# A change to a kernel

A Trainium2 kernel in raw Bass. Each change is traced through the code before it is run; then its result is given, and at the end why.

## The inputs

From the reference program:

~~~python
kernel_name = 'mk_prb_d2_jaxref_r8_184e05'
~~~

The reference program's inputs, by name, type and shape:

~~~text
L0_attn_h_t: float32 [8, 1024, 128]
L0_attn_W_DQ: float32 [128, 32]
L0_attn_b_DQ: float32 [32]
L0_attn_W_UQ: float32 [32, 1024]
L0_attn_b_UQ: float32 [1024]
L0_attn_W_DKV: float32 [128, 32]
L0_attn_b_DKV: float32 [32]
L0_attn_W_UK: float32 [32, 1024]
L0_attn_b_UK: float32 [1024]
L0_attn_W_UV: float32 [32, 1024]
L0_attn_b_UV: float32 [1024]
L0_attn_W_QR: float32 [32, 256]
L0_attn_b_QR: float32 [256]
L0_attn_W_KR: float32 [128, 32]
L0_attn_b_KR: float32 [32]
L0_attn_W_O: float32 [1024, 128]
L0_attn_b_O: float32 [128]
L0_ffn_router_w: float32 [8, 128]
L0_ffn_w_gate: float32 [8, 256, 128]
L0_ffn_w_up: float32 [8, 256, 128]
L0_ffn_w_down: float32 [8, 128, 256]
L1_attn_qkv_w: float32 [384, 128]
L1_attn_qkv_b: float32 [384]
L1_attn_proj_w: float32 [128, 128]
L1_attn_proj_b: float32 [128]
L1_ffn_router_weight: float32 [8, 128]
L1_ffn_router_bias: float32 [8]
L1_ffn_gate_up_proj: float32 [8, 512, 128]
L1_ffn_gate_up_proj_bias: float32 [8, 512]
L1_ffn_down_proj: float32 [8, 128, 256]
L1_ffn_down_proj_bias: float32 [8, 128]
~~~

## The kernel

This version passes the check below. Parts that the changes do not touch are left out, as marked.

~~~python
from contextlib import ExitStack
import numpy as np
import concourse.bass as bass
from concourse import mybir
F32 = mybir.dt.float32
F32R = mybir.dt.float32r
ALU = mybir.AluOpType
ACT = mybir.ActivationFunctionType
X = mybir.AxisListType.X
P = 128
BATCH = 8
SEQ = 1024
NT = SEQ // P
D = 128
BANK = 512
HALVES = SEQ // BANK
HQ = P // 2
STRIPS = slice(0, HQ), slice(HQ, P)
LN_EPS = 1e-5
H0, DK, DC, DR = 8, 128, 32, 32
KD = DC + DR
SCALE = 1.0 / float(np.sqrt(DK + DR))
QUAD = P // DC
QUADS = H0 // QUAD
GROUPS = QUADS * NT
TILES = GROUPS * QUAD
T_LAG = 2
QUERY_LEAD = 1
QUAD_STEPS = QUERY_LEAD + NT * QUAD
TAIL_STEPS = 8
PERIOD = QUAD_STEPS + TAIL_STEPS
INV_LAG = 1
VALUES_LAG = 3
SCALES_LAG = 6
SCALED_LAG = 7
OUTPUT_STEPS = (PERIOD + QUAD_STEPS + 1, PERIOD + QUAD_STEPS + 3, PERIOD + QUAD_STEPS + 7)
OUTPUT_TILES = (range(0, 4), range(4, NT - 1), range(NT - 1, NT))
EARLY_APPLY = range(0, 3)
LATE_APPLY = range(3, NT - 1)
PLACES_STEP = QUERY_LEAD + QUAD - 1 + SCALED_LAG
PLACES_STEPS = 8
ROUTER_EXP_STEPS = (6, 14)
COMBINE_STEP = PERIOD + 16
NORM_STATS = 8
NORM_VAR = 13
NORM_APPLY = 17
NEXT_STEP = PERIOD + QUAD_STEPS + 2
NEXT_TOKENS_STEP = PERIOD + QUAD_STEPS + 6
NEXT_KEYS = 29
H1, D1 = 16, 8
EPS1 = 1e-6
E, F = 8, 256
FH = F // P
UNITS = E * FH * HALVES
JITTER2 = 0.02
TOP_K = 4
ALPHA, LIMIT = 1.702, 7.0
MINUS_INF = -3.0e38
EARLY_UNITS = 4
FLOW_SIGMOID = 2
SIGMOID_UNIT = 3
FLOW_SUMS = 4
FLOW_WEIGHTS = (4, 5, 6, 7, 8, 9)
FLOW_BIAS = 22
FLOW_SUMS2 = 12
FLOW_CONSERVED = (11, 12, 13, 14)
FLOW_ALLOC = 15
FLOW_VALUES = 16
FLOW_KV = 20
FLOW_OUT = 22
FLOW_HEADS = 25
FLOW_PROJ = 28
DOWN_LAG = 4
DVE_STEPS = 61
DVE_STEPS_BEFORE = 2
GATE_SLOTS = 4
UNITS_EACH = FH * HALVES
CHUNKS = E * FH
CHUNK_SLOTS = 4
CHUNK = 2 * 2 * P
BLOCKS = (2 * SEQ + E * (P - 1)) // P
ROWS = BLOCKS * P
BLOCK_GROUPS = -(-BLOCKS // 4)
TRANSPOSE_LAG = 2
BLOCK_DOWN_LAG = 4
GATHERS = 4
LATE_BLOCK = 9
PREP_FIRST = 1 + NT + BLOCKS
def group_blocks(q):
    return range(4 * q, min(4 * q + 4, BLOCKS))
def tile_of(w):
    quad, s = divmod(w, PERIOD)
    if not 0 <= quad < QUADS or not QUERY_LEAD <= s < QUAD_STEPS:
        return None
    return quad * NT * QUAD + s - QUERY_LEAD
def heads_of(w):
    quad, s = divmod(w, PERIOD)
    if not 0 <= quad < QUADS or s > 2:
        return ()
    return [(quad * QUAD, quad * QUAD + 1), (quad * QUAD + 2,), (quad * QUAD + 3,)][s]
def group_at(w, lag):
    t = tile_of(w - lag)
    return t // QUAD if t is not None and t % QUAD == QUAD - 1 else None
class Signal:
    def __init__(self, sem, per, start):
        self.sem, self.per, self.start = sem, per, start
    def at(self, b, k):
        return k if b is None else b.times(self.per) + (self.start + k)
class Sequence:
    def __init__(self, index):
        self.index = index
    def times(self, n):
        return self.index * n
def two_layer_kernel(nc, ins, out):
    with ExitStack() as ctx:
        def sb(name, shape, dt=F32):
            return ctx.enter_context(nc.sbuf_tensor(name, shape, dt))
        def signal(name, per=0, start=0):
            return Signal(ctx.enter_context(nc.semaphore(name)), per, start)
        x_in = sb("x_in", [P, NT, D])
        x_mid = sb("x_mid", [P, NT, D])
        xT_first = sb("xT_first", [P, SEQ])
        stats = sb("stats", [P, NT, 6])
        mean_var = sb("mean_var", [P, NT, 2])
        var_eps = sb("var_eps", [P, NT])
        rstd = sb("rstd", [P, NT])
        spare = sb("spare", [P, 2])
        minus_half = sb("minus_half", [P, NT])
        keys = sb("keys", [P, 2, BANK], F32R)
        q_parts = sb("q_parts", [P, QUAD, 2, SEQ], F32R)
        probs = sb("probs", [P, 3, SEQ])
        probsT = sb("probsT", [P, 2 * QUAD, SEQ])
        latent = sb("latent", [P, NT, DC])
        neg_max = sb("neg_max", [P, 4])
        row_sum = sb("row_sum", [P, 2, QUAD])
        inv_sum = sb("inv_sum", [P, 2, QUAD])
        out_room = sb("out_room", [P, BANK])
        scale_sb = out_room[:, 0:2 * P].rearrange("p (a b) -> p a b", a=2)
        o_latent = sb("o_latent", [P, QUADS, NT, P])
        q_flat = q_parts[:, :, :, :].rearrange("p a b c -> p (a b c)")
        x_high, x_low = q_flat[:, 4 * SEQ:5 * SEQ], q_flat[:, 5 * SEQ:6 * SEQ]
        w_split = sb("w_split", [P, CHUNK_SLOTS, 2, 2 * P], F32R)
        w_parts = nc.dram_tensor("w_parts", (CHUNKS, P, CHUNK), F32, kind="Internal").ap()
# ... lines 144 to 153 left out
        def heads(x):
            return x.rearrange("p n (h d) -> p n h d", d=D1)
        def per_head(x):
            return x.rearrange("p (n h) -> p n h", n=NT).unsqueeze(3).to_broadcast([P, NT, H1, D1])
# ... lines 158 to 173 left out
        gate_rows = nc.dram_tensor("gate_rows", (E, SEQ), F32, kind="Internal").ap()
# ... lines 175 to 189 left out
        x_norm = [x_norm_first[:, :, :], probs[:, 2, :].rearrange("p (n d) -> p n d", d=D)]
# ... lines 191 to 199 left out
        before = sb("before", [P, P])
# ... lines 201 to 203 left out
        x_rows = nc.dram_tensor("x_rows", (ROWS, D), F32, kind="Internal").ap()
        y_rows = nc.dram_tensor("y_rows", (ROWS, D), F32, kind="Internal").ap()
# ... lines 206 to 211 left out
        earlier = sb("earlier", [P, E, E])
# ... lines 213 to 234 left out
        def prep(parts, *shape):
            n = int(np.prod(shape))
            v = room[0:parts, take[0]:take[0] + n]
            take[0] += n
            return v.rearrange("p (a b) -> p a b", a=shape[0]) if len(shape) > 1 else v
        uq_T = prep(P, H0, DC + 1)
        uk_T = prep(P, H0, DC)
        uv_T = prep(P, H0, DC)
        wo_heads = prep(P, H0, D)
        b_uv = prep(P, H0)
        dq_T = prep(DC, D)
        b_dq1 = prep(DC + 1, 1)
        q_rope = prep(DC + 1, H0, DR)
        absorbed = prep(DC + 1, H0, P)
        b_o_in = prep(P, D)
        ps = ctx.enter_context(nc.psum_tensor("ps", [P, 8, BANK], F32))
        def turn_bank(t, c):
            return 4 + (2 * t + c) % 3
        def half_turned(t, c):
            return ps[:, turn_bank(t, c), :].rearrange("p (k q) -> p k q", k=NT)
        def half_of(t, c):
            return probsT[:, t % (2 * QUAD), :].rearrange("p (k q) -> p k q", k=NT)[:, :, c * HQ:(c + 1) * HQ]
        def banks(a, n=2):
            return ps[:, a:a + n, :].rearrange("p a b -> p (a b)")
        early_in = signal("early_in")
        late_in = signal("late_in")
        pool_consts = signal("pool_consts")
        prep_mm = signal("prep_mm")
        prep_sb = signal("prep_sb")
        prep_act = signal("prep_act")
        x_loaded = signal("x_loaded", 16, start=16)
        x_taken = signal("x_taken", 1)
        y_stored = signal("y_stored", 16, start=1)
        dve_step = signal("dve_step", DVE_STEPS, start=DVE_STEPS_BEFORE)
        var_ready = signal("var_ready", 3, start=1)
        rstd_ready = signal("rstd_ready", 3, start=1)
        norm_ready = signal("norm_ready", 2 * NT, start=NT)
        normT_ready = signal("normT_ready", 4, start=2)
        xT_ready = signal("xT_ready", 4, start=2)
        k_proj = signal("k_proj", 1, start=1)
        keys_high = signal("keys_high", 2, start=2)
        keys_ready = signal("keys_ready", 2, start=2)
        latent_mm = signal("latent_mm", 1, start=1)
        latent_ready = signal("latent_ready", 1, start=1)
        logits_taken = signal("logits_taken", 1, start=1)
        q_proj = signal("q_proj", H0)
        q_high = signal("q_high", H0)
        q_ready = signal("q_ready", H0)
        scores_ready = signal("scores_ready", TILES)
        max_ready = signal("max_ready", TILES)
        exp_done = signal("exp_done", TILES)
        pT_low = signal("pT_low", TILES)
# ... lines 287 to 379 left out
        EARLY = 16 * (len(early) + len(early_rows))
        LATE = 16 * (len(late) + len(late_rows))
        block = ctx.enter_context(nc.Block())
        @block.sync
        def _(sp):
# ... lines 385 to 406 left out
            def load_chunk(f):
                f %= CHUNKS
                sp.dma_start(w_split[:, f % CHUNK_SLOTS, :, :].rearrange("p h c -> p (h c)").bitcast(F32), w_parts[f, :, :]
                             ).then_inc(w_loaded[f % CHUNK_SLOTS].sem, 16)
            for f in range(CHUNK_SLOTS):
                load_chunk(f)
            for index in range(BATCH):
                b = Sequence(index)
                sp.wait_ge(norm_ready.sem, norm_ready.at(b, 0))
                sp.wait_ge(x_taken.sem, x_taken.at(b, 1))
                sp.dma_start(x_in[:, :, :], ins["x"][bass.ds((index + 1) % BATCH, 1), :, :].rearrange("a (n p) d -> p (a n) d", p=P)
# ... lines 418 to 429 left out
                def load_row(e):
                    if e >= GATE_SLOTS:
                        sp.wait_ge(h_ready.sem, h_ready.at(b, (e - GATE_SLOTS + 1) * UNITS_EACH))
                    sp.dma_start(gate_bc[:, e % GATE_SLOTS, :], gate_rows[e, :].partition_broadcast(P)
                                 ).then_inc(rows_ready[e % GATE_SLOTS].sem, 16)
# ... lines 435 to 446 left out
        def _(pool):
# ... lines 448 to 451 left out
            nc.gpsimd.memset(earlier[:, :, :], 1.0).then_inc(pool_consts.sem, 1)
            pool.wait_ge(pool_consts.sem, 5)
            nc.gpsimd.affine_select(out=ident[:, :], in_=ident[:, :], compare_op=ALU.not_equal, fill=1.0, base=0,
                                    pattern=[[-1, P]], channel_multiplier=1).then_inc(pool_consts.sem, 1)
            nc.gpsimd.affine_select(out=same_head[:, :, :], in_=same_head[:, :, :], compare_op=ALU.is_ge, fill=0.0,
                                    base=0, pattern=[[-D1, H1], [0, D1]], channel_multiplier=1
                                    ).then_inc(pool_consts.sem, 1)
            pool.wait_ge(pool_consts.sem, 7)
            nc.gpsimd.affine_select(out=same_head[:, :, :], in_=same_head[:, :, :], compare_op=ALU.is_ge, fill=0.0,
                                    base=D1 - 1, pattern=[[D1, H1], [0, D1]], channel_multiplier=-1
# ... lines 462 to 465 left out
            nc.gpsimd.memset(before[:, :], 1.0).then_inc(pool_consts.sem, 1)
            pool.wait_ge(pool_consts.sem, 10)
            nc.gpsimd.affine_select(out=before[:, :], in_=before[:, :], compare_op=ALU.is_ge, fill=0.0, base=-1,
                                    pattern=[[1, P]], channel_multiplier=-1).then_inc(pool_consts.sem, 1)
            nc.gpsimd.memset(probs[:, :, :], 0.0).then_inc(rows_zeroed.sem, 1)
            def inverse_deviation(b, k, tiles=slice(0, NT)):
                pool.wait_ge(var_ready.sem, var_ready.at(b, k))
                nc.gpsimd.tensor_tensor(rstd[:, tiles], var_eps[:, tiles], minus_half[:, tiles], ALU.pow
                                        ).then_inc(rstd_ready.sem, 1)
            inverse_deviation(None, 1)
            pool.wait_ge(prep_sb.sem, PREP_FIRST + H0 + 4)
            for index in range(BATCH):
                b = Sequence(index)
                pool.wait_ge(y_stored.sem, y_stored.at(b, 0))
                pool.wait_ge(x_loaded.sem, x_loaded.at(b, 0))
                nc.gpsimd.tensor_tensor(x_mid[:, :, :], x_in[:, :, :],
                                        b_o[:, :].unsqueeze(1).to_broadcast([P, NT, D]), ALU.add
                                        ).then_inc(x_taken.sem, 1)
                pool.wait_ge(pos_ready.sem, pos_ready.at(b, 1))
                nc.gpsimd.tensor_tensor(pool_spare[:, 0:1], minus_half[:, 0:1], minus_half[:, 0:1], ALU.mult)
                for k in range(2):
                    for n in range(NT):
                        nc.gpsimd.indirect_dma_start(
                            out=x_rows[:, :], out_offset=bass.IndirectOffsetOnAxis(pos_i[:, k * NT + n:k * NT + n + 1], 0),
                            in_=x_norm[0][:, n, :], in_offset=None).then_inc(scattered.sem, 16)
                inverse_deviation(b, 1)
                pool.wait_ge(ys_stored.sem, ys_stored.at(b, 16 * BLOCK_GROUPS))
                nc.gpsimd.tensor_tensor(pool_spare[:, 1:2], minus_half[:, 0:1], minus_half[:, 0:1], ALU.mult)
                for n in range(NT):
# ... lines 495 to 501 left out
                for u in range(UNITS):
                    e, c = u // (FH * HALVES), u % HALVES
                    if u % UNITS_EACH == 0:
                        slot, use = e % GATE_SLOTS, e // GATE_SLOTS
                        pool.wait_ge(rows_ready[slot].sem, rows_ready[slot].at(b, 16 * (use + 1)))
                    pool.wait_ge(gu_done.sem, gu_done.at(b, u + 1))
                    if u >= 5:
                        pool.wait_ge(down_done.sem, down_done.at(b, u - 4))
                    nc.gpsimd.tensor_tensor(ffn_h[u % 5], ffn_gu[:, u % 3, :],
                                            gate_bc[:, e % GATE_SLOTS, c * BANK:(c + 1) * BANK], ALU.mult
                                            ).then_inc(h_ready.sem, 1)
                    if u == FLOW_WEIGHTS[4]:
                        pool.wait_ge(inv_flow_ready.sem, inv_flow_ready.at(b, 1))
                        nc.gpsimd.tensor_tensor(heads(weighted[:, :, D:2 * D]), heads(flow_k),
                                                per_head(inv_flow[:, 1, :]), ALU.mult).then_inc(weighted_k.sem, 1)
                    if u == FLOW_BIAS:
                        if index == 0:
                            pool.wait_ge(late_in.sem, LATE)
                        pool.wait_ge(norm_ready.sem, norm_ready.at(b, 2 * NT))
                        nc.gpsimd.tensor_tensor(x_mid[:, :, :], x_mid[:, :, :],
                                                b_proj[:, :].unsqueeze(1).to_broadcast([P, NT, D]), ALU.add
                                                ).then_inc(bias_added.sem, 1)
                    if u == FLOW_VALUES:
                        pool.wait_ge(flow_act.sem, flow_act.at(b, 2))
                        nc.gpsimd.tensor_tensor(heads(v_comp), heads(flow_v), per_head(source_exp), ALU.mult
                                                ).then_inc(v_ready.sem, 1)
        @block.scalar
        def _(act):
            def copy_xT(b, l, before, bank):
                for c in range(2):
                    act.wait_ge(normT_ready.sem, normT_ready.at(b, before + c + 1))
                    nc.scalar.copy(xT[l][:, c * BANK:(c + 1) * BANK], ps[:, bank + c, :]).then_inc(xT_ready.sem, 1)
            def router_exp(b, k):
                act.wait_ge(shift_ready.sem, shift_ready.at(b, k + 1))
                src = r_c if k == 1 else r_a
                nc.scalar.activation(r_exp[:, k % 2, :, :], src[:, :, :], ACT.Exp).then_inc(r_exp_done.sem, 1)
            def copy_gatesT(b):
                act.wait_ge(gateT_mm.sem, gateT_mm.at(b, 1))
                nc.scalar.copy(gate_wT, banks(4)[0:E, :]).then_inc(gateT_ready.sem, 1)
            def experts_out(b):
                for c in range(HALVES):
                    act.wait_ge(down_done.sem, down_done.at(b, UNITS))
                    nc.scalar.copy(y_T[:, c * BANK:(c + 1) * BANK], ps[:, 4 + c, :]).then_inc(yT_ready.sem, 1)
            def make_keys_high(b):
                act.wait_ge(k_proj.sem, k_proj.at(b, 1))
                for c, rows in enumerate(STRIPS):
                    nc.scalar.activation(keys[rows, 0, :], ps[rows, 6 + c, :], ACT.Identity, bias=b_k[rows, :]
                                         ).then_inc(keys_high.sem, 1)
            copy_xT(None, 0, 0, 6)
# ... lines 551 to 559 left out
            for index in range(BATCH):
                b = Sequence(index)
                def query_high(h):
                    act.wait_ge(q_proj.sem, q_proj.at(b, h + 1))
                    nc.scalar.activation(q_parts[:, h % QUAD, 0, :], banks(2 * (h % QUAD)), ACT.Identity,
                                         bias=b_q[:, h:h + 1]).then_inc(q_high.sem, 1)
                def split_high():
                    act.wait_ge(xT_ready.sem, xT_ready.at(b, 4))
                    nc.scalar.copy(x_high, xT[1]).then_inc(x_high_ready.sem, 1)
                def attention_step(w):
                    t = tile_of(w - T_LAG)
                    if t is not None:
                        if t >= 2 * QUAD:
                            act.wait_ge(u_ready.sem, u_ready.at(b, t // QUAD - 1))
                        if index == 0 and t == QUAD:
                            act.wait_ge(parts_stored[0].sem, 16)
                        act.wait_ge(pT_low.sem, pT_low.at(b, t + 1))
                        nc.scalar.copy(half_of(t, 0), half_turned(t, 0)).then_inc(low_copied.sem, 1)
                    g = group_at(w, SCALES_LAG)
                    if g is not None:
                        if g >= 2:
                            act.wait_ge(u_scaled.sem, u_scaled.at(b, g - 1))
                        act.wait_ge(u_ready.sem, u_ready.at(b, g + 1))
                        nc.scalar.copy(scale_sb[:, g % 2, :], ps[:, 7, P:2 * P]).then_inc(scale_ready.sem, 1)
                    for h in heads_of(w):
                        query_high(h)
                    t = tile_of(w)
                    if t is not None:
                        if t >= 3:
                            act.wait_ge(pT_high.sem, pT_high.at(b, t - 2))
                        g = t // QUAD
                        if g >= 2 and t % QUAD == 0:
                            act.wait_ge(inv_ready.sem, inv_ready.at(b, g - 1))
                        if index == 0 and t == 0:
                            act.wait_ge(rows_zeroed.sem, 17)
                        act.wait_ge(max_ready.sem, max_ready.at(b, t + 1))
                        nc.scalar.activation(probs[:, t % 3, :], banks(2 * (t % 2)), ACT.Exp,
                                             bias=neg_max[:, t % 4:t % 4 + 1],
                                             accum_out=row_sum[:, g % 2, t % QUAD:t % QUAD + 1]
                                             ).then_inc(exp_done.sem, 1)
                    if w in ROUTER_EXP_STEPS:
                        router_exp(b, ROUTER_EXP_STEPS.index(w))
                    if w == NEXT_STEP:
                        copy_xT(b, 0, 0, 2)
                for w in range(QUAD_STEPS + T_LAG):
                    attention_step(w)
                def tokens_high(q):
                    n = len(group_blocks(q)) * P
                    act.wait_ge(xsT_mm.sem, xsT_mm.at(b, q + 1))
                    nc.scalar.copy(xs_parts[0][:, 4 * P * q:4 * P * q + n], ps[:, 2, 0:n]).then_inc(xs_high_ready.sem, 1)
                tokens_high(0)
                for j in range(BLOCKS + BLOCK_DOWN_LAG):
                    if QUAD_STEPS + T_LAG + j < PERIOD:
                        attention_step(QUAD_STEPS + T_LAG + j)
                    if j < BLOCKS:
# ... lines 615 to 620 left out
                    i = j - TRANSPOSE_LAG
                    if 0 <= i < BLOCKS:
                        if i >= 4:
                            act.wait_ge(ys_mm.sem, ys_mm.at(b, i // 4))
                        act.wait_ge(hT_mm.sem, hT_mm.at(b, i + 1))
                        nc.scalar.copy(block_hT[i % 3], ps[:, 3 + i % 2, 0:F]).then_inc(hT_copied.sem, 1)
                    if j % 4 == 1 and j // 4 + 1 < BLOCK_GROUPS:
                        tokens_high(j // 4 + 1)
                    if index == 0 and j == LATE_BLOCK:
                        act.wait_ge(late_in.sem, LATE)
                        nc.scalar.mul(w_down[1][:, :, :], w_down[1][:, :, :], 1.0 / ALPHA).then_inc(prep_act.sem, 1)
                for w in range(PERIOD, 2 * PERIOD):
                    if w == PERIOD + QUERY_LEAD:
                        act.wait_ge(ys_stored.sem, ys_stored.at(b, 16 * BLOCK_GROUPS))
                    attention_step(w)
                copy_xT(b, 1, 2, 4)
                split_high()
                router_exp(b, 2)
                if index == 0:
                    act.wait_ge(limits_ready.sem, 3)
                for u in range(UNITS):
                    act.wait_ge(gu_ready.sem, gu_ready.at(b, u + 1))
                    nc.scalar.activation(ffn_g[:, u % 3, :], ps[:, u % 2, :], ACT.Relu, scale=-1.0,
                                         bias=room_of_gate[:, u // HALVES:u // HALVES + 1]).then_inc(gate_lim.sem, 1)
                    if u == 0:
                        copy_gatesT(b)
                    if u == SIGMOID_UNIT:
                        act.wait_ge(z_ready.sem, z_ready.at(b, NT))
                        nc.scalar.activation(qkv[:, :, 0:2 * D], qkv[:, :, 0:2 * D], ACT.Tanh, scale=0.5
                                             ).then_inc(sig_tanh.sem, 1)
                    act.wait_ge(gate_lim.sem, gate_lim.at(b, u + 1))
                    if u >= 3:
                        act.wait_ge(gu_done.sem, gu_done.at(b, u - 2))
                    nc.scalar.activation(ffn_s[:, u % 3, :], ffn_g[:, u % 3, :], ACT.Silu, scale=-ALPHA,
                                         bias=silu_bias[:, 0:1]
                                         ).then_inc(silu_done.sem, 1)
                    if u in (FLOW_SUMS2, FLOW_SUMS2 + 1):
# ... lines 658 to 660 left out
                    if u == FLOW_ALLOC:
                        act.wait_ge(conserved_ready.sem, conserved_ready.at(b, 1))
                        nc.scalar.activation(sink_alloc, conserved[:, 0, :], ACT.Tanh, scale=0.5
                                             ).then_inc(flow_act.sem, 1)
                        nc.scalar.activation(source_exp, conserved[:, 1, :], ACT.Exp).then_inc(flow_act.sem, 1)
# ... lines 666 to 674 left out
        def _(dve):
# ... lines 676 to 682 left out
            def link(ins, aggregates_next=False):
                count[0] += 1
                ins.then_inc(dve_step.sem, 1)
                dve.wait_ge(dve_step.sem, dve_step.at(b, count[0]))
                if aggregates_next:
                    nc.vector.memset(spare[:, 0:1], 0.0)
            def norm_stats(x, tiles):
                for n in tiles:
                    last = nc.vector.bn_stats(stats[:, n, :], x[:, n, :])
                return last
            def norm_variance(first=0, end=NT):
                for n in range(first, end):
                    last = nc.vector.bn_aggr(mean_var[:, n, :], stats[:, n, :])
                link(last)
                nc.vector.tensor_scalar(var_eps[:, first:end], mean_var[:, first:end, 1], LN_EPS, None, ALU.add
                                        ).then_inc(var_ready.sem, 1)
            def norm_apply(l, x, tiles):
                for n in tiles:
                    nc.vector.tensor_scalar(x_norm[l][:, n, :], x[:, n, :], mean_var[:, n, 0:1], rstd[:, n:n + 1],
                                            ALU.subtract, ALU.mult).then_inc(norm_ready.sem, 1)
            def make_keys():
                for c, rows in enumerate(STRIPS):
                    dve.wait_ge(keys_high.sem, keys_high.at(b, c + 1))
                    nc.vector.scalar_tensor_tensor(keys[rows, 1, :], ps[rows, 6 + c, :], b_k[rows, :],
                                                   keys[rows, 0, :].bitcast(F32), ALU.add, ALU.subtract
                                                   ).then_inc(keys_ready.sem, 1)
            def take_latents(b, bank):
                dve.wait_ge(latent_mm.sem, latent_mm.at(b, 1))
                both = ps[:, bank, 0:NT * (DC + E)].rearrange("p (n c) -> p n c", n=NT)
                nc.vector.tensor_copy(logits_first[:, :, :], both[:, :, DC:DC + E]).then_inc(logits_taken.sem, 1)
                nc.vector.tensor_tensor(latent[:, :, :], both[:, :, 0:DC],
                                        b_dkv[:, :].unsqueeze(1).to_broadcast([P, NT, DC]), ALU.add
                                        ).then_inc(latent_ready.sem, 1)
# ... lines 716 to 718 left out
            norm_variance()
            dve.wait_ge(rstd_ready.sem, 1)
            norm_apply(0, x_in, range(NT))
            assert count[0] == DVE_STEPS_BEFORE, count[0]
# ... lines 723 to 752 left out
            for index in range(BATCH):
                b, count[0] = Sequence(index), 0
                def wide(v):
                    return v.unsqueeze(2).to_broadcast([P, NT, E])
# ... lines 757 to 866 left out
                def experts_add(b):
                    for c in range(2):
                        dve.wait_ge(y_mm.sem, y_mm.at(b, c + 1))
                        nc.vector.tensor_tensor(
                            x_mid[:, 4 * c:4 * c + 4, :], x_mid[:, 4 * c:4 * c + 4, :],
                            ps[:, 6 + c, :].rearrange("p (n d) -> p n d", d=D), ALU.add).then_inc(y_added.sem, 1)
                route, place = route_two(), places()
                def split_low():
                    dve.wait_ge(x_high_ready.sem, x_high_ready.at(b, 1))
                    nc.vector.tensor_tensor(x_low, xT[1], x_high.bitcast(F32), ALU.subtract
                                            ).then_inc(x_low_ready.sem, 1)
                def attention_step(w):
# ... lines 879 to 892 left out
                    for h in heads_of(w):
                        dve.wait_ge(q_high.sem, q_high.at(b, h + 1))
                        nc.vector.scalar_tensor_tensor(
                            q_parts[:, h % QUAD, 1, :], banks(2 * (h % QUAD)), b_q[:, h:h + 1],
                            q_parts[:, h % QUAD, 0, :].bitcast(F32), ALU.add, ALU.subtract).then_inc(q_ready.sem, 1)
                        if h == 0 and index > 0:
                            experts_add(Sequence(index - 1))
# ... lines 900 to 914 left out
                    if COMBINE_STEP <= w < COMBINE_STEP + 2 * NT:
# ... lines 916 to 920 left out
                        else:
                            dve.wait_ge(combined.sem, combined.at(b, 2 * n + 1))
                        nc.vector.scalar_tensor_tensor(x_mid[:, n, :], y_pair[:, choice, n, :],
                                                       (r_s1, r_s2)[choice][:, n:n + 1], x_mid[:, n, :],
                                                       ALU.mult, ALU.add).then_inc(combined.sem, 1)
                    g = group_at(w, INV_LAG)
# ... lines 927 to 931 left out
                    if w - 1 in OUTPUT_STEPS:
                        c = OUTPUT_STEPS.index(w - 1)
                        if c == 0:
                            dve.wait_ge(combined.sem, combined.at(b, 2 * NT))
                        dve.wait_ge(o_ready.sem, o_ready.at(b, c + 1))
                        tiles = OUTPUT_TILES[c]
                        first, end = tiles[0], tiles[-1] + 1
                        nc.vector.tensor_tensor(x_mid[:, first:end, :], x_mid[:, first:end, :],
                                                banks(0)[:, first * P:end * P].rearrange("p (n d) -> p n d", d=D), ALU.add
                                                ).then_inc(o_added.sem, 1)
                        dve.wait_ge(o_added.sem, o_added.at(b, c + 1))
                        last = norm_stats(x_mid, tiles)
                        if c >= 1:
                            link(last, aggregates_next=True)
                        if c == 1:
                            norm_variance(0, NT - 1)
                        if c == 2:
                            norm_variance(NT - 1, NT)
                            norm_apply(1, x_mid, LATE_APPLY)
                    if w == 2 * PERIOD - 1:
                        dve.wait_ge(rstd_ready.sem, rstd_ready.at(b, 2))
                        norm_apply(1, x_mid, EARLY_APPLY)
                for w in range(QUAD_STEPS + T_LAG):
                    attention_step(w)
                def tokens_low(q):
                    n = len(group_blocks(q)) * P
                    dve.wait_ge(xs_high_ready.sem, xs_high_ready.at(b, q + 1))
                    nc.vector.tensor_tensor(xs_parts[1][:, 4 * P * q:4 * P * q + n], ps[:, 2, 0:n],
                                            xs_parts[0][:, 4 * P * q:4 * P * q + n].bitcast(F32), ALU.subtract
                                            ).then_inc(xs_low_ready.sem, 1)
                def outputs(q):
                    part = group_blocks(q)
                    dve.wait_ge(ys_mm.sem, ys_mm.at(b, q + 1))
                    nc.vector.tensor_copy(ys[:, part[0]:part[-1] + 1, :].rearrange("p j d -> p (j d)"),
                                          ps[:, 5 + q % 2, 0:len(part) * D]).then_inc(ys_ready.sem, 1)
                assert next(route, "end") == "end" and next(place, "end") == "end"
                for j in range(BLOCKS + BLOCK_DOWN_LAG + 1):
                    if QUAD_STEPS + T_LAG + j < PERIOD:
                        attention_step(QUAD_STEPS + T_LAG + j)
                    if j == 0:
# ... lines 972 to 1000 left out
                    if NORM_APPLY <= j < NORM_APPLY + NT // 2:
                        k = j - NORM_APPLY
                        if k == 0:
                            dve.wait_ge(scattered.sem, scattered.at(b, 16 * 2 * NT))
                            dve.wait_ge(rstd_ready.sem, rstd_ready.at(b, 1))
                        norm_apply(0, x_in, (2 * k, 2 * k + 1))
                for w in range(PERIOD, 2 * PERIOD + 1):
                    attention_step(w)
                dve.wait_ge(rstd_ready.sem, rstd_ready.at(b, 3))
                norm_apply(1, x_mid, range(NT - 1, NT))
                def limits(u):
                    f = u // HALVES
                    dve.wait_ge(gu_ready.sem, gu_ready.at(b, u + 1))
                    if u >= 3:
                        dve.wait_ge(gu_done.sem, gu_done.at(b, u - 2))
                    nc.vector.tensor_scalar(ffn_u[u % 3], ps[:, 2 + u % 2, :], b_up[:, f:f + 1], 1.0 + LIMIT,
                                            ALU.add, ALU.min).then_inc(up_lim.sem, 1)
                def biased(n):
                    dve.wait_ge(qkv_mm.sem, qkv_mm.at(b, n + 1))
                    nc.vector.tensor_tensor(qkv[:, n, :], ps[:, 6 + n % 2, 0:3 * D], b_qkv[:, :], ALU.add
                                            ).then_inc(z_ready.sem, 1)
                def product(u):
                    dve.wait_ge(up_lim.sem, up_lim.at(b, u + 1))
                    dve.wait_ge(silu_done.sem, silu_done.at(b, u + 1))
                    if u >= 3:
                        dve.wait_ge(h_ready.sem, h_ready.at(b, u - 2))
                    nc.vector.scalar_tensor_tensor(ffn_gu[:, u % 3, :], ffn_u[u % 3], 1.0 - LIMIT,
                                                   ffn_s[:, u % 3, :], ALU.max, ALU.mult).then_inc(gu_done.sem, 1)
# ... lines 1029 to 1042 left out
                def flow_products(x, total):
                    link(nc.vector.scalar_tensor_tensor(tmp, x, EPS1, total.unsqueeze(1).to_broadcast([P, NT, D]),
                                                        ALU.add, ALU.mult))
                def flow_sums(dst):
                    link(nc.vector.tensor_reduce(dst, tmp.rearrange("p n (h d) -> p (n h) d", d=D1), X, ALU.add))
                def flow_step(u):
# ... lines 1049 to 1106 left out
                    if u == FLOW_PROJ - 1:
                        dve.wait_ge(bias_added.sem, bias_added.at(b, 1))
                        for c in range(2):
                            dve.wait_ge(proj_mm.sem, proj_mm.at(b, c + 1))
                            nc.vector.tensor_tensor(
                                x_mid[:, 4 * c:4 * c + 4, :], x_mid[:, 4 * c:4 * c + 4, :],
                                ps[:, 6 + c, :].rearrange("p (n d) -> p n d", d=D), ALU.add
                            ).then_inc(proj_added.sem, 1)
                for u in range(UNITS):
                    if u >= 2 and u + 1 < UNITS:
                        limits(u + 1)
                    if u >= 1:
                        product(u)
                    flow_step(u)
                    if u == NEXT_KEYS:
                        make_keys()
                dve.wait_ge(proj_added.sem, proj_added.at(b, 2))
                if index == BATCH - 1:
                    experts_add(b)
                assert count[0] == DVE_STEPS, count[0]
        @block.tensor
        def _(pe):
            def transpose_norm(b, l, bank):
                for n in range(NT):
                    pe.wait_ge(norm_ready.sem, norm_ready.at(b, l * NT + n + 1))
                    mm = nc.tensor.transpose(ps[:, bank + n // 4, (n % 4) * P:(n % 4 + 1) * P], x_norm[l][:, n, :],
                                             ident[:, :])
                    if n % 4 == 3:
                        mm.then_inc(normT_ready.sem, 1)
            def key_projection(b):
                pe.wait_ge(xT_ready.sem, xT_ready.at(b, 2))
                for c in range(HALVES):
                    mm = nc.tensor.matmul(ps[:, 6 + c, :], w_k[:, :], xT[0][:, c * BANK:(c + 1) * BANK],
                                          start=True, stop=True)
                mm.then_inc(k_proj.sem, 1)
            def latents(b, bank, tiles):
                pe.wait_ge(xT_ready.sem, xT_ready.at(b, 2))
                for n in tiles:
                    mm = nc.tensor.matmul(ps[:, bank, n * (DC + E):(n + 1) * (DC + E)], xT[0][:, n * P:(n + 1) * P],
                                          w_tokens[:, :], start=True, stop=True)
                if tiles[-1] == NT - 1:
                    mm.then_inc(latent_mm.sem, 1)
            def router(b, bank):
                for n in range(NT):
                    if n % 4 == 0:
                        pe.wait_ge(xT_ready.sem, xT_ready.at(b, 2 + n // 4 + 1))
                    mm = nc.tensor.matmul(ps[:, bank, n * E:(n + 1) * E], xT[1][:, n * P:(n + 1) * P], w_router1[:, :],
                                          start=True, stop=True)
                mm.then_inc(logits_mm.sem, 1)
            def gates_transpose(b):
                pe.wait_ge(gate_ready.sem, gate_ready.at(b, 1))
                for n in range(NT):
                    mm = nc.tensor.transpose(ps[0:E, 4 + n // 4, (n % 4) * P:(n % 4 + 1) * P], gate_w[:, n, :],
                                             ident[:, :])
                mm.then_inc(gateT_mm.sem, 1)
# ... lines 1162 to 1180 left out
                def down(u):
                    f, c = u // HALVES, u % HALVES
                    pe.wait_ge(h_ready.sem, h_ready.at(b, u + 1))
                    nc.tensor.matmul(ps[:, 4 + c, :], w_down[1][:, f, :], ffn_h[u % 5], start=False,
                                     stop=(f == E * FH - 1)).then_inc(down_done.sem, 1)
                def down_biases():
                    pe.wait_ge(gateT_ready.sem, gateT_ready.at(b, 1))
                    for c in range(HALVES):
                        nc.tensor.matmul(ps[:, 4 + c, :], b_down[:, :], gate_wT[:, c * BANK:(c + 1) * BANK],
                                         start=True, stop=False)
                def qkv_tile(n):
                    if n >= 2:
                        pe.wait_ge(z_ready.sem, z_ready.at(b, n - 1))
                    nc.tensor.matmul(ps[:, 6 + n % 2, 0:3 * D], xT[1][:, n * P:(n + 1) * P], w_qkv[:, :],
                                     start=True, stop=True).then_inc(qkv_mm.sem, 1)
# ... lines 1196 to 1227 left out
                def tokens(q):
                    if q == 0:
                        pe.wait_ge(xs_loaded.sem, xs_loaded.at(b, 16))
                    else:
                        pe.wait_ge(xs_low_ready.sem, xs_low_ready.at(b, q))
                    for i, j in enumerate(group_blocks(q)):
                        mm = nc.tensor.transpose(ps[:, 2, i * P:(i + 1) * P], xs[:, j, :], ident[:, :])
                    mm.then_inc(xsT_mm.sem, 1)
                def gate_up(j):
                    if j % 4 == 0:
                        pe.wait_ge(xs_low_ready.sem, xs_low_ready.at(b, j // 4 + 1))
                    if j >= 2:
                        pe.wait_ge(block_done.sem, block_done.at(b, j - 1))
                    at = slice(j * P, (j + 1) * P)
                    for part, (h, x) in enumerate(((0, 0), (0, 1), (1, 0))):
                        mm = nc.tensor.matmul(ps[:, j % 2, :], xs_parts[x][:, at],
                                              w_res_flat[:, bass.ds(first[j] * 4 + h * 2 * F, 2 * F)],
                                              start=(part == 0), stop=(part == 2))
                    mm.then_inc(block_mm.sem, 1)
                def turn(j):
                    pe.wait_ge(block_done.sem, block_done.at(b, j + 1))
                    if j >= 2:
                        pe.wait_ge(hT_copied.sem, hT_copied.at(b, j - 1))
                    for i in range(FH):
                        mm = nc.tensor.transpose(ps[:, 3 + j % 2, i * P:(i + 1) * P], block_h[j % 3][:, i * P:(i + 1) * P],
                                                 ident[:, :])
                    mm.then_inc(hT_mm.sem, 1)
                def down(j):
                    q = j // 4
                    pe.wait_ge(hT_copied.sem, hT_copied.at(b, j + 1))
                    if j % 4 == 0 and q >= 2:
                        pe.wait_ge(ys_ready.sem, ys_ready.at(b, q - 1))
                    for i in range(FH):
                        mm = nc.tensor.matmul(ps[:, 5 + q % 2, (j % 4) * D:(j % 4 + 1) * D],
                                              block_hT[j % 3][:, i * P:(i + 1) * P],
                                              w_down_flat[:, bass.ds(first[j] + i * D, D)],
                                              start=(i == 0), stop=(i == FH - 1))
                    if j % 4 == 3 or j == BLOCKS - 1:
                        mm.then_inc(ys_mm.sem, 1)
# ... lines 1267 to 1308 left out
            for index in range(BATCH):
                b = Sequence(index)
                def scores(t):
                    j, n = t % QUAD, (t // QUAD) % NT
                    if t == 0:
                        pe.wait_ge(keys_ready.sem, keys_ready.at(b, 0))
                    if n == 0:
                        pe.wait_ge(q_ready.sem, q_ready.at(b, (t // (NT * QUAD)) * QUAD + j + 1))
                    for part, (q, k) in enumerate(((0, 0), (0, 1), (1, 0))):
                        for c, rows in enumerate(STRIPS):
                            mm = nc.tensor.matmul(ps[:, 2 * (t % 2) + c, :], q_parts[rows, j, q, n * P:(n + 1) * P],
                                                  keys[rows, k, :], start=(part == 0), stop=(part == 2))
                    mm.then_inc(scores_ready.sem, 1)
                def transpose_probs(t):
                    pe.wait_ge(exp_done.sem, exp_done.at(b, t + 1))
                    if t == 0:
                        pe.wait_ge(latent_ready.sem, latent_ready.at(b, 0))
                        pe.wait_ge(y_added.sem, y_added.at(b, 0))
                    if t % (NT * QUAD) == 0:
                        pe.wait_ge(q_ready.sem, q_ready.at(b, (t // (NT * QUAD) + 1) * QUAD))
                    if t == NT * QUAD:
                        pe.wait_ge(ys_ready.sem, ys_ready.at(b, BLOCK_GROUPS))
                    if t >= 1:
                        pe.wait_ge(low_copied.sem, low_copied.at(b, t))
                    if t >= 2:
                        pe.wait_ge(high_copied.sem, high_copied.at(b, t - 1))
                    for k in range(NT):
                        for c, done in enumerate((pT_low, pT_high)):
                            rows = STRIPS[c]
                            mm = nc.tensor.transpose(ps[:, turn_bank(t, c), k * HQ:(k + 1) * HQ],
                                                     probs[rows, t % 3, k * P:(k + 1) * P], ident[rows, rows])
                            if k == NT - 1:
                                mm.then_inc(done.sem, 1)
                def values(g, i):
                    if i == 0:
# ... lines 1344 to 1347 left out
                    for k in range(2 * i, 2 * i + 2):
                        for j in range(QUAD):
                            nc.tensor.matmul(ps[DC * j:DC * (j + 1), 7, 0:P], latent[:, k, :],
                                             probsT[:, (g % 2) * QUAD + j, k * P:(k + 1) * P],
                                             start=(k == 0), stop=(k == NT - 1))
                    if g == 0 and i == NT // 2 - 1:
                        pe.wait_ge(chosen_ready.sem, chosen_ready.at(b, 1))
                        counts = 2 * P + (NT + 1) * E
# ... lines 1356 to 1369 left out
                def output(c):
                    tiles = OUTPUT_TILES[c]
                    pe.wait_ge(u_scaled.sem, u_scaled.at(b, GROUPS - NT + tiles[-1] + 1))
                    if c == 0:
                        pe.wait_ge(exp_done.sem, exp_done.at(b, TILES - 1))
                    for n in tiles:
                        for quad in range(QUADS):
                            mm = nc.tensor.matmul(ps[:, n // 4, (n % 4) * P:(n % 4 + 1) * P], o_latent[:, quad, n, :],
                                                  w_o[:, quad, :], start=(quad == 0), stop=(quad == QUADS - 1))
                    mm.then_inc(o_ready.sem, 1)
# ... lines 1380 to 1394 left out
                def attention_step(w):
                    for h in heads_of(w):
                        if h == QUAD or h == 0 and index > 0:
                            continue
                        queries(h)
                    if w == NEXT_STEP:
                        transpose_norm(b, 0, 2)
                    if w == NEXT_TOKENS_STEP:
                        latents(b, 6, range(0, 3))
                    t = tile_of(w)
                    if t is not None:
                        if t % (NT * QUAD) >= 2:
                            pe.wait_ge(exp_done.sem, exp_done.at(b, t - 1))
                        scores(t)
                    t = tile_of(w - T_LAG)
                    if t is not None:
                        transpose_probs(t)
                    if w in OUTPUT_STEPS:
                        output(OUTPUT_STEPS.index(w))
                    for i in range(NT // 2):
                        g = group_at(w, VALUES_LAG + i)
                        if g is not None:
                            values(g, i)
                def attention_tail(j):
                    if j == BLOCKS + 2:
                        queries(QUAD)
                    if QUAD_STEPS + T_LAG + j < PERIOD:
                        attention_step(QUAD_STEPS + T_LAG + j)
# ... lines 1423 to 1491 left out
                def next_queries():
                    if index + 1 < BATCH:
                        pe.wait_ge(gate_lim.sem, gate_lim.at(b, UNITS))
                        pe.wait_ge(up_lim.sem, up_lim.at(b, UNITS))
                        queries(0)
                experts(b, flow_step, next_queries)
def kernel(**inputs):
    import concourse.bacc as _bacc
    from concourse.bass_utils import run_bass_kernel_spmd as _run
    def get(name):
        return np.asarray(inputs[name])
    def head_T(w, heads):
        return w.reshape(w.shape[0], heads, -1).transpose(2, 1, 0)
    def stack(w, bias):
        return np.concatenate([w, bias[None, :]], axis=0)
    a0, a1, f0, f1 = "L0_attn_", "L1_attn_", "L0_ffn_", "L1_ffn_"
# ... lines 1508 to 1511 left out
    def gate_up(gate, up):
        return np.stack([w.transpose(2, 0, 1).reshape(D, E * FH, P) for w in (gate, up)], axis=2)
    def down(w):
        return w.transpose(2, 0, 1).reshape(FH, P, E, D).transpose(1, 2, 0, 3).reshape(P, E * FH, D)
    def column(bias):
        return bias.reshape(E * FH, P).T
    arrays = {
# ... lines 1519 to 1549 left out
    ins = {k[3:]: nc.dram_tensor(k, v.shape, mybir.dt.from_np(v.dtype), kind="ExternalInput").ap()
           for k, v in arrays.items()}
    out = nc.dram_tensor("out", (BATCH, SEQ, D), F32, kind="ExternalOutput").ap()
# ... lines 1553 to 1557 left out
~~~

## The check

Each version is built for the chip and then run in the instruction-level simulator with its race detector on. The run must end, and the outputs must be finite and agree with the reference within bounds. A version can fail by a data race, a semaphore race, a deadlock, NaN or inf, wrong values, a read of memory that it has not written, or a refusal by the build. The simulator fills memory that was never written with NaN and refuses most reads of bytes that still belong to an earlier tile.

## Change 1, to the kernel above

~~~diff
--- before.py
+++ after.py
@@ -124,6 +124,7 @@
         mean_var = sb("mean_var", [P, NT, 2])
         var_eps = sb("var_eps", [P, NT])
         rstd = sb("rstd", [P, NT])
+        minus_mean = sb("minus_mean", [P, len(EARLY_APPLY)])
         spare = sb("spare", [P, 2])
         minus_half = sb("minus_half", [P, NT])
         keys = sb("keys", [P, 2, BANK], F32R)
@@ -249,7 +250,7 @@
         b_o_in = prep(P, D)
         ps = ctx.enter_context(nc.psum_tensor("ps", [P, 8, BANK], F32))
         def turn_bank(t, c):
-            return 4 + (2 * t + c) % 3
+            return 4 + (2 * (t % (NT * QUAD)) + c) % 3
         def half_turned(t, c):
             return ps[:, turn_bank(t, c), :].rearrange("p (k q) -> p k q", k=NT)
         def half_of(t, c):
@@ -268,7 +269,9 @@
         dve_step = signal("dve_step", DVE_STEPS, start=DVE_STEPS_BEFORE)
         var_ready = signal("var_ready", 3, start=1)
         rstd_ready = signal("rstd_ready", 3, start=1)
-        norm_ready = signal("norm_ready", 2 * NT, start=NT)
+        norm_ready = signal("norm_ready", 2 * NT - len(EARLY_APPLY), start=NT)
+        mean_scaled = signal("mean_scaled", 1)
+        norm_act = signal("norm_act", len(EARLY_APPLY))
         normT_ready = signal("normT_ready", 4, start=2)
         xT_ready = signal("xT_ready", 4, start=2)
         k_proj = signal("k_proj", 1, start=1)
@@ -517,7 +520,8 @@
                     if u == FLOW_BIAS:
                         if index == 0:
                             pool.wait_ge(late_in.sem, LATE)
-                        pool.wait_ge(norm_ready.sem, norm_ready.at(b, 2 * NT))
+                        pool.wait_ge(norm_ready.sem, norm_ready.at(b, 2 * NT - len(EARLY_APPLY)))
+                        pool.wait_ge(norm_act.sem, norm_act.at(b, len(EARLY_APPLY)))
                         nc.gpsimd.tensor_tensor(x_mid[:, :, :], x_mid[:, :, :],
                                                 b_proj[:, :].unsqueeze(1).to_broadcast([P, NT, D]), ALU.add
                                                 ).then_inc(bias_added.sem, 1)
@@ -633,6 +637,10 @@
                     if w == PERIOD + QUERY_LEAD:
                         act.wait_ge(ys_stored.sem, ys_stored.at(b, 16 * BLOCK_GROUPS))
                     attention_step(w)
+                act.wait_ge(mean_scaled.sem, mean_scaled.at(b, 1))
+                for n in EARLY_APPLY:
+                    nc.scalar.activation(x_norm[1][:, n, :], x_mid[:, n, :], ACT.Identity, scale=rstd[:, n:n + 1],
+                                         bias=minus_mean[:, n:n + 1]).then_inc(norm_act.sem, 1)
                 copy_xT(b, 1, 2, 4)
                 split_high()
                 router_exp(b, 2)
@@ -947,10 +955,11 @@
                             norm_variance(0, NT - 1)
                         if c == 2:
                             norm_variance(NT - 1, NT)
+                            dve.wait_ge(rstd_ready.sem, rstd_ready.at(b, 2))
+                            nc.vector.scalar_tensor_tensor(minus_mean[:, :], mean_var[:, EARLY_APPLY[0]:EARLY_APPLY[-1] + 1, 0],
+                                                           -1.0, rstd[:, EARLY_APPLY[0]:EARLY_APPLY[-1] + 1],
+                                                           ALU.mult, ALU.mult).then_inc(mean_scaled.sem, 1)
                             norm_apply(1, x_mid, LATE_APPLY)
-                    if w == 2 * PERIOD - 1:
-                        dve.wait_ge(rstd_ready.sem, rstd_ready.at(b, 2))
-                        norm_apply(1, x_mid, EARLY_APPLY)
                 for w in range(QUAD_STEPS + T_LAG):
                     attention_step(w)
                 def tokens_low(q):
@@ -1128,7 +1137,10 @@
         def _(pe):
             def transpose_norm(b, l, bank):
                 for n in range(NT):
-                    pe.wait_ge(norm_ready.sem, norm_ready.at(b, l * NT + n + 1))
+                    if l == 1 and n in EARLY_APPLY:
+                        pe.wait_ge(norm_act.sem, norm_act.at(b, n + 1))
+                    else:
+                        pe.wait_ge(norm_ready.sem, norm_ready.at(b, l * (NT - len(EARLY_APPLY)) + n + 1))
                     mm = nc.tensor.transpose(ps[:, bank + n // 4, (n % 4) * P:(n % 4 + 1) * P], x_norm[l][:, n, :],
                                              ident[:, :])
                     if n % 4 == 3:
@@ -1324,8 +1336,8 @@
                     if t == 0:
                         pe.wait_ge(latent_ready.sem, latent_ready.at(b, 0))
                         pe.wait_ge(y_added.sem, y_added.at(b, 0))
-                    if t % (NT * QUAD) == 0:
-                        pe.wait_ge(q_ready.sem, q_ready.at(b, (t // (NT * QUAD) + 1) * QUAD))
+                    if t % (NT * QUAD) < 2:
+                        pe.wait_ge(q_ready.sem, q_ready.at(b, t // (NT * QUAD) * QUAD + 3 + t % (NT * QUAD)))
                     if t == NT * QUAD:
                         pe.wait_ge(ys_ready.sem, ys_ready.at(b, BLOCK_GROUPS))
                     if t >= 1:
~~~

### Trace

**1. The hunks in order.**
- New SBUF `minus_mean` [P, 3].
- `turn_bank` counts tiles within a quad; this affects banks 4 to 6.
- `norm_ready` goes from 16 to 13 increments per batch. Signals `mean_scaled` (1) and `norm_act` (3) are new.
- Pool's `FLOW_BIAS` wait is split over `norm_ready` 13 and `norm_act` 3.
- ScalarE gains three Identity activations writing `x_norm[1]` tiles 0 to 2.
- VectorE loses the `EARLY_APPLY` step and gains a product writing `minus_mean`.
- `transpose_norm` waits on either counter.
- `transpose_probs` waits on `q_ready` for its first two tiles instead of once for all four heads.

**2. Bank map.** `NT * QUAD` is 32, so tiles 0 to 31 keep their banks. In quad 1 tile 32 moves from 5/6 to 4/5, tile 33 uses 6/4, tile 34 uses 5/6, tile 62 uses 4/5 and tile 63 uses 6/4. Within a quad, the low bank of tile t was last used by the high half of t-2. `high_copied.at(b, t - 1)` covers that. The high bank was last used by the low half of t-1, covered by `low_copied.at(b, t)`. A middle trip, tile 40 (local 8): banks 5 and 6; tile 38 high is 4+13%3=5 and tile 39 low is 4+14%3=6. Both waits match.

**3. The restart at tile 32.** Does tile 32's low half in bank 4 meet tile 31's high half, also in bank 4? `high_copied.at(b, 31)` covers only tile 30. However, `t == NT * QUAD` also waits for `ys_ready.at(b, BLOCK_GROUPS)`. That is incremented by VectorE in the block loop, while tile 31's step is w = 34, where `QUAD_STEPS + T_LAG + j < PERIOD` still runs attention steps. The placing of VectorE's high copy is left out, but tail steps up to w = 40 precede the last `outputs`, and the PSUM page gives VectorE a strict FIFO queue. The block transposes in banks 3/4 also lie between, and `down(j)` waits on their `hT_copied`. Bank 5/6 outputs are covered by the same `ys_ready`.

**4. Queries against transposes.** Head 2 or 6 occupies banks 4/5 and head 3 or 7 banks 6/7. New waits: t=0 gets 0+3+0=3, t=1 gets 4, t=32 gets 4+3=7, t=33 gets 8. Tile 0 writes 4/5 after heads 0 to 2 are drained; tile 1 writes 6/4 after head 3. VectorE waits `q_high` before its own `q_ready`, so ScalarE's read is included. Bank 7 is first written by `values` at lag 3 after tile 3, past tile 1's wait. The `latent_ready` and `y_added` waits at t=0 remain. This pairing would have failed with the old map in quad 1 (tile 32 in 5/6); the new map makes it hold.

**5. The end of quad 1.** Tile 63 now has its low half in bank 6, and `latents(b, 6, range(0, 3))` writes bank 6 at w = 41+33+6 = 80. Is the ScalarE copy done? It is issued at w = 76-1 = 75 (tile 63 is at w=73, plus 2). `latents` waits `xT_ready.at(b, 2)`, incremented by `copy_xT(b, 0, 0, 2)` at w = 76 on ScalarE, a strict FIFO, after that copy. The wait closes bank 6. Bank 4 next takes `transpose_norm(b, 1, 4)`, treated in step 8.

**6. Producing `minus_mean`.** `PERIOD` is 41, and the last output step is 81, so c == 2 runs on VectorE at w = 82. The old early apply ran at w = 81; its `rstd_ready.at(b, 2)` wait moves ahead of the product, and `LATE_APPLY` follows it. The mean entries 0 to 2 were written at c == 1 by `norm_variance(0, NT - 1)` and passed through `link`. The call follows the kernel's argument order: (mean × -1) × rstd, operands [P, 3], both SBUF inputs from partition 0. `link` is not called, so `DVE_STEPS` is undisturbed. Pool's second and third deviation calls are in left-out lines; the old early apply used the same wait for the same tiles.

**7. ScalarE's three writes.** Each computes rstd·x − mean·rstd, which is the normalization. The Trainium skill states on its ScalarE page that scale and bias may be per-partition [128,1] pointers. `minus_mean` is covered by `mean_scaled`. `rstd` is covered through VectorE's preceding wait. `x_mid` tiles 0 to 2 were finished at c == 0 on VectorE before that increment. The destination is `probs` slot 2, last holding tile 62: its transposes precede `output(2)` on TensorE, and VectorE waited `o_ready` 3 before incrementing `mean_scaled`. The write is ordered.

**8. Consumers and reuse.** In batch b, `norm_ready` receives 8 for layer 0, 4 for tiles 3 to 6, and 1 for tile 7: 13. `transpose_norm` at l=1 asks 5+3+1=9 for n=3 and 13 for n=7; l=0 still asks 1 to 8. The prologue supplies 8, equal to `start`. Tiles 0 to 2 ask `norm_act` 3b+1 to 3b+3. Bank 4, last read by VectorE for tile 63, is safe because `norm_act` follows `mean_scaled`, and group 15's values, scaling and output all need that half copied. Bank 5 is older.

Pool overwrites `x_mid` only after `norm_act` 3, and the next batch's `rstd` comes later on Pool. VectorE's next `minus_mean` follows its `bias_added` wait, which descends from that Pool wait. The next exp into slot 2 follows `copy_xT(b, 1, 2, 4)`, which waits `normT_ready`.

**9. Could the waits circle?** ScalarE waits for `mean_scaled` after step 81. VectorE reaches it through `o_ready` 3 and Pool's deviation, which depends on `var_ready` from c == 1. The printed path needs nothing that ScalarE issues after that wait. TensorE waits for `norm_act`, and ScalarE waits for TensorE only afterwards, in `copy_xT`. SP's `norm_ready.at(b, 0)` becomes 13b+8, reached with the prologue's 8 and the 13 increments of each previous batch. No cycle appears.

**10. Weighing.** The riskiest access is `latents` in bank 6 after the remap, closed by `pe.wait_ge(xT_ready.sem, xT_ready.at(b, 2))`; next is the transpose into bank 4, closed through `norm_act`. The left-out users of banks 4 to 6 and of `norm_ready` remain a residual risk. The forecast is that the version passes.

Verdict before the run: it passes the check (chance of passing: 87 in 100).

### Result

The version passed the check.

## Why change 1 passed

A near version failed with a data race:

~~~text
PsumBankConflict: PSUM bank conflict (core 0): PE WRITE(ps) and the earlier Activation READ(ps) both use PSUM bank 6, partitions 0-31, and nothing orders them: the earlier instruction is Activation instruction #144 and engine PE is only synchronized with Activation instructions through #143.
Prior Instruction I-2768 : ACT Activation wait:S[q_proj]>=8 out=[dt.float32r@q_parts_set+6144:[[8192, 128], [1, 1024]]] in=[dt.float32@ps_set+3072:[[4096, 128], [1, 1024]], dt.float32@b_q_set+7:[[8, 128], [1, 1]], 1, 0] func=ActivationFunctionType.Identity  update:S[q_high]++1
[cut]
~~~

From that version to this one:

~~~diff
--- before.py
+++ after.py
@@ -251,5 +251,5 @@
         ps = ctx.enter_context(nc.psum_tensor("ps", [P, 8, BANK], F32))
         def turn_bank(t, c):
-            return 4 + (2 * t + c) % 3
+            return 4 + (2 * (t % (NT * QUAD)) + c) % 3
         def half_turned(t, c):
             return ps[:, turn_bank(t, c), :].rearrange("p (k q) -> p k q", k=NT)
~~~

The place most likely to break is `transpose_probs` at tile 32, where quad 1 begins. The change lets it start after `q_ready` 7 instead of 8, so head 7 may still be being read out of PSUM. Head 7 sits at `banks(2 * (h % QUAD))`, banks 6 and 7.

With `4 + (2 * (t % (NT * QUAD)) + c) % 3`, tile 32 writes banks 4 and 5, the banks of head 6. Its own wait, 1·4+3+0 = 7, covers that head. Tile 33 writes 6 and 4, and waits for 8. VectorE increments `q_ready` after waiting on `q_high`, so ScalarE's read is covered too.

The near version keeps `4 + (2 * t + c) % 3`. There tile 32 falls in banks 5 and 6 (64%3=1, 65%3=2) while waiting only for 7. The message shows exactly the unordered read: ScalarE's Identity activation waiting `S[q_proj]>=8`, input at `ps_set+3072`, which is bank 6, so head 7. The PE write is not printed; likely it is tile 32's high half.

The deciding rule, from the message and the PSUM page: two engines on one bank and quadrant must be ordered.

On a chip. No chip run of this version is shown, and a pass in the simulator leaves that open.

The trace in hindsight. The forecast was right. Step 4 decided it: it paired each wait with its bank and said the old map would have failed with "tile 32 in 5/6", which the near run bears out. One false step: step 3 places tile 31's transposes at w = 34 "where `QUAD_STEPS + T_LAG + j < PERIOD` still runs attention steps"; that condition starts at 35, and w = 34 belongs to `range(QUAD_STEPS + T_LAG)`. Its conclusion stands. Steps 3 and 8 rest on the left-out high copy, step 6 on Pool's left-out deviation calls, and step 10 leaves other bank users open. The pass settles these doubts for the simulator only.

To carry over. When one wait for several heads is split per tile, recompute for the first tiles of every quad which PSUM banks the tile writes and which head last held them, because a bank rotation of period 3 need not restart with the quad.
